# A change to a kernel

A Trainium2 kernel in raw Bass. Each change is traced through the code before it is run; then its result is given, and at the end why.

## The inputs

From the reference program:

~~~python
kernel_name = 'mk_decoder_preln_d1_seqx_r4_f8b758'
~~~

The reference program's inputs, by name, type and shape:

~~~text
x: float32 [16, 128, 256]
ctx_512: float32 [16, 128, 128]
L0_attn_w_qkv: float32 [3072, 256]
L0_attn_w_proj: float32 [256, 1024]
L0_attn_b_proj: float32 [256]
L0_xattn_Wq: float32 [256, 1024]
L0_xattn_Wk: float32 [128, 1024]
L0_xattn_Wv: float32 [128, 1024]
L0_xattn_Wo: float32 [1024, 256]
L0_xattn_bo: float32 [256]
L0_ffn_wi_w: float32 [1024, 256]
L0_ffn_wo_w: float32 [256, 1024]
L0_ffn_lora_As: float32 [8, 16, 256]
L0_ffn_lora_Bs: float32 [8, 1024, 16]
L0_ffn_top_k_indices: int32 [2]
L0_ffn_top_k_values: float32 [2]
~~~

## The kernel

This version passes the check below. Parts that the changes do not touch are left out, as marked.

~~~python
import numpy as np
import concourse.bass as bass
from concourse import mybir
from concourse.alu_op_type import AluOpType as ALU
F32 = mybir.dt.float32
F32R = mybir.dt.float32r
BF16 = mybir.dt.bfloat16
I16 = mybir.dt.int16
I32 = mybir.dt.int32
ACT = mybir.ActivationFunctionType
AX = mybir.AxisListType.X
P = 128
B, NT, D = 16, 128, 256
H, DH = 16, 64
E = H * DH
F = 1024
CTX = 128
RANK = 16
GB = 4
G = B // GB
TOK = GB * NT
KD = D // P
NP = H // 2
NF = F // P
NQ = 4
STEP = 256
QW = E // NQ
FIX = 4096.0
GROW = 1.0 + 2.0 ** -22
LOW = -(8.0 * FIX - 1.0)
# ... lines 31 to 42 left out
LAG = 3
def build(nc, x, ctxT, wqk, wv, wp, b_proj, wB, bo, wiT, wdT, lora_AT, lora_BT, top_i, top_v, out):
    place, mem = sbuf_map(nc)
    def sb(name, shape, dtype, at=None):
        return place(name, shape, dtype, at)[0]
    x_sb = sb("x_sb", [P, B, D], F32)
    region_a = mem["at"]
    wqk_hi = sb("wqk_hi", [P, NP, KD, 2, P], F32R)
    wqk_lo, wqk_at, _ = place("wqk_lo", [P, NP, KD, 2, P], F32R)
    wv_hi = sb("wv_hi", [P, NQ, KD, QW], F32R)
    wv_lo, wv_at, _ = place("wv_lo", [P, NQ, KD, QW], F32R)
    region_p = mem["at"]
    wp_hi = sb("wp_hi", [P, NP, D], F32R)
    wp_lo, wp_at, _ = place("wp_lo", [P, NP, D], F32R)
    region_b = mem["at"]
    wB_hi = sb("wB_hi", [P, 6, E], F32R)
    wB_lo, wB_at, _ = place("wB_lo", [P, 6, E], F32R)
    wqk_raw = sb("wqk_raw", [P, NP, KD, 2, P], F32, at=wqk_at)
    wv_raw = sb("wv_raw", [P, NQ, KD, QW], F32, at=wv_at)
    wp_raw = sb("wp_raw", [P, NP, D], F32, at=wp_at)
    wB_raw = sb("wB_raw", [P, 6, E], F32, at=wB_at)
    raw_b = sb("raw_b", [P, E], F32)
    xn = sb("xn", [P, GB, D], F32)
    xnT_hi = sb("xnT_hi", [P, KD, TOK], F32R)
    xnT_lo = sb("xnT_lo", [P, KD, TOK], F32R)
    v_sb = sb("v_sb", [P, GB, E], F32)
    q_sb = sb("q_sb", [P, 2, TOK], F32)
    k_sb = sb("k_sb", [P, 2, TOK], F32)
    e_sb = sb("e_sb", [P, 2, 8, NT], F32)
    p_int = sb("p_int", [P, 2, 8, NT], I16)
    s_sgn = sb("s_sgn", [P, 2, TOK], BF16)
    o_sgn = sb("o_sgn", [P, TOK], BF16)
    aT_sb = sb("aT_sb", [P, 8, NT], F32)
    oT_hi = sb("oT_hi", [P, TOK], F32R)
    oT_lo = sb("oT_lo", [P, TOK], F32R)
    sgn = sb("sgn", [P, 2, TOK], BF16)
    ri = sb("ri", [P, 2, TOK], I16)
# ... lines 80 to 86 stand in the diff
    bn_st = sb("bn_st", [P, GB, 6], F32)
    mv = sb("mv", [P, GB, 2], F32)
# ... lines 89 to 96 left out
    bias_b = sb("bias_b", [P, D], F32)
    growth = sb("growth", [P, 8], F32)
# ... lines 99 to 105 stand in the diff
    wd_lo, wd_at, nxt = place("wd_lo", [P, NF, D], F32R, at=nxt)
    p_f, _, nxt = place("p_f", [P, 2, 8, NT], F32, at=nxt)
    cT_raw, _, nxt = place("cT_raw", [P, TOK], F32, at=nxt)
    cT_hi, _, nxt = place("cT_hi", [P, TOK], F32R, at=nxt)
    cT_lo, _, nxt = place("cT_lo", [P, TOK], F32R, at=nxt)
    idx_sb, _, nxt = place("idx_sb", [1, 2], I32, at=nxt)
    assert nxt <= region_p
    wi_raw = sb("wi_raw", [P, KD, F], F32, at=wi_at)
    wd_raw = sb("wd_raw", [P, NF, D], F32, at=wd_at)
    lb1T, _, nxt = place("lb1T", [96, F], F32R, at=region_p)
    lb2T, _, nxt = place("lb2T", [96, F], F32R, at=nxt)
    laT_hi, _, nxt = place("laT_hi", [P, KD, P], F32R, at=nxt)
    laT_lo, _, nxt = place("laT_lo", [P, KD, P], F32R, at=nxt)
    lb_raw, _, nxt = place("lb_raw", [96, F], F32, at=nxt)
    la_raw, _, nxt = place("la_raw", [P, KD, 2 * RANK], F32, at=nxt)
    assert nxt <= region_b
    hid0, _, nxt = place("hid0", [P, 2, TOK], F32, at=region_b)
    relu1, _, nxt = place("relu1", [P, TOK], F32, at=nxt)
    hid, _, nxt = place("hid", [P, TOK], F32, at=nxt)
    lowT, _, nxt = place("lowT", [96, TOK], F32R, at=nxt)
    oT2_hi, _, nxt = place("oT2_hi", [P, TOK], F32R, at=nxt)
    oT2_lo, _, nxt = place("oT2_lo", [P, TOK], F32R, at=nxt)
# ... lines 128 to 130 left out
    banks = [nc.alloc_psum_tensor(f"bank{i}", [P, 512], F32) for i in range(8)]
    y_ps = banks[0:2]
    proj_ps = banks[2:4]
    s_ps = banks[4:6]
    t_ps = banks[6]
# ... lines 136 to 140 left out
    def sem(name):
        return nc.alloc_semaphore(name)
    ld_x = [None] + [sem(f"ld_x{g}") for g in range(1, G)]
    ld_x0 = [sem(f"ld_x0_{b}") for b in range(GB)]
    ld_qk = [sem(f"ld_qk{s}") for s in range(NP)]
    ld_v = [sem(f"ld_v{q}") for q in range(NQ)]
    lh_qk = [None] + [sem(f"lh_qk{s}") for s in range(1, NP)]
    lh_v = [None] + [sem(f"lh_v{q}") for q in range(1, NQ)]
    lh_wp, lh_wB, lh_wi, lh_wd = (sem(n) for n in ("lh_wp", "lh_wB", "lh_wi", "lh_wd"))
    ld_wp, ld_b, ld_bb, ld_top, out_done = (sem(n) for n in ("ld_wp", "ld_b", "ld_bb", "ld_top", "out_done"))
    ld_wB, ld_ctx, ld_idx = sem("ld_wB"), sem("ld_ctx"), sem("ld_idx")
    ld_wi, ld_wd, ld_la, ld_lb = (sem(n) for n in ("ld_wi", "ld_wd", "ld_la", "ld_lb"))
    g_warm = sem("g_warm")
    w0_hi, w0_lo, w_lo, wB_done, g_tick = sem("w0_hi"), sem("w0_lo"), sem("w_lo"), sem("wB_done"), sem("g_tick")
    b_chi, b_clo, b_blk, b_q, b_k, b_v = (
# ... lines 156 to 162 stand in the diff
    g_const, g_rstd, g_pow = sem("g_const"), sem("g_rstd"), sem("g_pow")
    idb = sem("idb")
    ln_bn, ln_mv, ln_xn, ln_T, ln_hi, ln_lo = (sem(n) for n in ("ln_bn", "ln_mv", "ln_xn", "ln_T", "ln_hi", "ln_lo"))
    g_veps = sem("g_veps")
    a_blk, a_sgn, a_ri, a_fx = sem("a_blk"), sem("a_sgn"), sem("a_ri"), sem("a_fx")
# ... lines 168 to 174 stand in the diff
        eng.wait_ge(s, value)
    LOW_ORDER = (("qk", 1), ("qk", 2), ("v", 1), ("qk", 3), ("qk", 4), ("v", 2), ("p", 0), ("qk", 5), ("p", 1),
# ... lines 177 to 188 left out
    wo_hi, wo_lo = (w[:, 4:6, :].rearrange("p a (t d) -> p (a t) d", d=D) for w in (wB_hi, wB_lo))
    with nc.Block() as block:
        @block.sync
        def _(sp):
            def load_x(g):
                sp.dma_start(x_sb[:, g * GB:(g + 1) * GB, :],
                             x[g * GB:(g + 1) * GB].rearrange("b p d -> p b d")).then_inc(ld_x[g], 16)
            for b in range(2):
                sp.dma_start(x_sb[:, b, :], x[b]).then_inc(ld_x0[b], 16)
# ... lines 198 to 208 left out
            sp.dma_start(bias_a[:, :], b_proj.partition_broadcast(P)).then_inc(ld_b, 16)
            for g in range(2, G):
                load_x(g)
            sp.dma_start(bias_b[:, :], bo.partition_broadcast(P)).then_inc(ld_bb, 16)
# ... lines 213 to 216 left out
            for g in range(G):
                wait(sp, b_clo, g)
                sp.dma_start(cT_raw[:, :], ctxT[:, g * TOK:(g + 1) * TOK]).then_inc(ld_ctx, 16)
                if g == 0:
                    sp.dma_start(wi_raw[:, :, :], wiT).then_inc(ld_wi, 16)
                    sp.dma_start(wd_raw[:, :, :], wdT).then_inc(ld_wd, 16)
                    sp.wait_ge(a_pj, NP * G)
                    sp.wait_ge(ld_idx, 16)
                    for k in range(2):
                        expert = sp.value_load(idx_sb[0:1, k:k + 1], min_val=0, max_val=lora_AT.shape[0] - 1)
                        sp.dma_start(la_raw[:, :, k * RANK:(k + 1) * RANK],
                                     lora_AT[bass.ds(expert, 1), :, :, :].rearrange("a p k r -> p (a k) r")).then_inc(ld_la, 16)
                        for j in range(3):
                            at = 32 * j + k * RANK
                            sp.dma_start(lb_raw[at:at + RANK, :],
                                         lora_BT[bass.ds(expert, 1), :, :].rearrange("a r f -> (a r) f")).then_inc(ld_lb, 16)
            for n in range(2 * G):
                sp.wait_ge(c_x, n + 1)
                sp.dma_start(out[2 * n:2 * n + 2].rearrange("b p d -> p b d"),
                             x_sb[:, 2 * n:2 * n + 2, :]).then_inc(out_done, 16)
            sp.wait_ge(out_done, 16 * 2 * G)
        @block.gpsimd
        def _(pool):
# ... lines 240 to 246 left out
            def minus_high(lo, raw, hi, width):
                for c in range(0, width, STEP):
                    last = nc.gpsimd.tensor_tensor(lo[:, c:c + STEP], raw[:, c:c + STEP], hi[:, c:c + STEP].bitcast(F32),
                                                   ALU.subtract)
                return last
            def make_low(kind, i):
                raw_in, hi_in = {"qk": (ld_qk, lh_qk), "v": (ld_v, lh_v), "p": ((ld_wp,) * 4, (lh_wp,) * 4)}[kind]
                pool.wait_ge(raw_in[i], 16)
# ... lines 255 to 261 stand in the diff
            nc.gpsimd.memset(units[:, 0:G, :], FIX * GROW).then_inc(g_const, 1)
            nc.gpsimd.memset(units[:, G:G + 1, :], 1.0).then_inc(g_const, 1)
# ... lines 264 to 266 left out
            def inv_std(n, scaled=False):
                wait(pool, ln_mv, n + 1)
                nc.gpsimd.sem_inc(g_tick, 1)
                nc.gpsimd.tensor_scalar(veps[:, :], mv[:, :, 1], EPS, None, ALU.add).then_inc(g_veps, 1)
                wait(pool, g_veps, n + 1)
                i = nc.gpsimd.tensor_tensor(rstd[:, :], veps[:, :], mhalf[:, :], ALU.pow)
                if scaled:
                    i.then_inc(g_pow, 1)
                    wait(pool, g_pow, n + 1)
                    i = nc.gpsimd.tensor_tensor(rstd[:, :], rstd[:, :],
                                                units[:, bass.ds(n, 1), :].rearrange("p a b -> p (a b)"), ALU.mult)
                i.then_inc(g_rstd, 1)
            def a_weights(n, half):
                wait(pool, a_rs, n + 1)
                wait(pool, a_p, n - 1)
                nc.gpsimd.tensor_tensor(rsc[:, half, :], rsum[:, half, :], growth[:, :], ALU.mult).then_inc(a_rsc, 1)
                wait(pool, a_T, n - 1)
                wait(pool, a_rsc, n + 1)
                nc.gpsimd.sem_inc(g_tick, 1)
                for t in range(8):
# ... lines 287 to 295 stand in the diff
                i.then_inc(a_x, 1)
# ... lines 297 to 308 stand in the diff
            for part in LOW_ORDER[0:6]:
                load_high(*part)
            pool.wait_ge(ln_xn, 1)
            for part in LOW_ORDER[0:3]:
                make_low(*part)
            for part in LOW_ORDER[6:9]:
                load_high(*part)
            for part in LOW_ORDER[3:5]:
                make_low(*part)
            nc.gpsimd.sem_inc(a_x, 2)
            for s in range(NP):
                a_slot(0, s, first=True)
                if s == 0:
                    for part in LOW_ORDER[9:]:
                        load_high(*part)
                if s < 4:
                    for part in LOW_ORDER[5 + (0, 3, 5, 7)[s]:5 + (3, 5, 7, 9)[s]]:
                        make_low(*part)
# ... lines 327 to 334 left out
            def b_weights(n, half):
                wait(pool, b_rs, n + 1)
                wait(pool, b_T, n - 1)
                nc.gpsimd.sem_inc(g_tick, 1)
# ... lines 339 to 351 stand in the diff
                    nc.gpsimd.dma_start(wi_hi[:, :, :], wiT).then_inc(lh_wi, 16)
                    nc.gpsimd.dma_start(wd_hi[:, :, :], wdT).then_inc(lh_wd, 16)
# ... lines 354 to 358 left out
                if s in (3, 4):
# ... lines 360 to 372 left out
                    minus_high(lo, raw, hi, 4 * D).then_inc(cw_lo, 1)
                if s == 5:
# ... lines 375 to 379 left out
                    for j in range(4):
                        i = nc.gpsimd.tensor_tensor(laT_lo[:, :, 32 * j:32 * j + 32], la_raw[:, :, :],
                                                    laT_hi[:, :, 32 * j:32 * j + 32].bitcast(F32), ALU.subtract)
                    i.then_inc(cw_lo, 1)
                if s in (6, 7):
# ... lines 385 to 389 left out
                    nc.gpsimd.tensor_scalar(lb_raw[:, :], lb_raw[:, :], lora_sign[:, 1 - k:2 - k], 0.0, ALU.mult,
                                            ALU.add).then_inc(g_lb, 1)
# ... lines 392 to 394 left out
                    nc.gpsimd.tensor_tensor(lbT[64:96, :], lb_raw[64:96, :], lbT[64:96, :].bitcast(F32),
                                            ALU.subtract).then_inc(g_lb, 1)
                    pool.wait_ge(g_lb, 5 + 3 * k)
            with pool.Fori(1, G) as g:
                for s in range(NP):
# ... lines 400 to 406 stand in the diff
                nc.gpsimd.tensor_tensor(xx, xx, near0[:, j, :], ALU.add).then_inc(b_x, 1)
            for g in range(G):
                inv_std(2 * G + g + 1)
        @block.tensor
        def _(pe):
            def split3(out_, w_pair, m_pair, first, last, **kw):
                (wh, wl), (mh, ml) = w_pair, m_pair
                pe.matmul(out_, wl, mh, start=first, stop=False, **kw)
# ... lines 415 to 422 stand in the diff
                prev_reads()
                for kt in range(KD):
                    for b in range(GB):
                        last = pe.transpose(proj_ps[kt][:, b * P:(b + 1) * P], xn[:, b, kt * P:(kt + 1) * P],
                                            ident[:, :])
# ... lines 428 to 439 stand in the diff
            def a_rows(g, s):
                m = 3 * s + 2
                a_block_free(g, m)
                for i in range(2):
                    b = 2 * (s % 2) + i
                    for kt in range(KD):
                        last = split3(proj_ps[m % 2][:, i * QW:(i + 1) * QW],
                                      [t[:, kt, b * P:(b + 1) * P] for t in (xnT_hi, xnT_lo)],
                                      [w[:, s // 2, kt, :] for w in (wv_hi, wv_lo)], i == 0 and kt == 0, kt == KD - 1,
                                      skip_group_check=True)
                last.then_inc(a_blk, 1)
            def a_transpose(n, half):
                wait(pe, a_p, n + 1)
                wait(pe, a_aT, n)
                for t in range(8):
                    last = pe.transpose(t_ps[:, t * 64:(t + 1) * 64].bitcast(BF16),
# ... lines 456 to 467 left out
            def project_out(n, p, ready, done, weights, y_free, batches=range(GB)):
# ... lines 469 to 471 left out
                for b in batches:
                    first = p == 0 and b % 2 == 0
                    last = split3(y_ps[b // 2][:, (b % 2) * D:(b % 2 + 1) * D],
# ... lines 475 to 489 left out
            def a_slot(g, s, first=False):
# ... lines 491 to 498 left out
                def project():
                    if not (first and s <= LAG):
# ... lines 501 to 503 left out
                        project_out(n - LAG - 1, p, a_olo, a_pj, (wp_hi, wp_lo), (a_z, 2 * g))
# ... lines 505 to 515 left out
                    gg = g if s >= LAG else g - 1
                    a_attend(n - LAG, p, BLOCKS * gg + 6 * (p // 2) + 6)
                if s == NP - 1:
# ... lines 519 to 524 stand in the diff
                a_slot(0, s, first=True)
            with pe.Fori(1, G) as g:
                for s in range(NP):
                    a_slot(g, s)
            pe.wait_ge(wB_done, 6)
            def b_block(g, s, what):
                if what == "q":
                    wait(pe, ln_lo, 2 * (G + g) + 2)
                    wait(pe, b_k, NP * g + s)
                    for kt in range(KD):
                        last = split3(one_ps[:, :], [w[kt][:, s * P:(s + 1) * P] for w in (wq_hi, wq_lo)],
                                      [t[:, kt, :] for t in (xnT_hi, xnT_lo)], kt == 0, kt == KD - 1)
# ... lines 537 to 551 left out
            def b_transpose(n, half):
                wait(pe, b_p, n + 1)
                if isinstance(n, int) and n == 0:
# ... lines 555 to 560 left out
            def b_attend(n, p, v_count):
                wait(pe, b_pT, n + 1)
                wait(pe, b_v, v_count)
                if isinstance(n, int) and n == 0:
# ... lines 565 to 572 left out
            def b_scores(g, n, s):
                wait(pe, b_q, n + 1)
                wait(pe, b_k, n + 1)
                if isinstance(n, int) and n == 0:
# ... lines 577 to 586 left out
            def b_slot(g, s, first=False, drain=False):
                n = NP * g + s
                lagged = not (first and s < LAG) and not (drain and s >= LAG)
                def transposes():
                    if first and s < LAG:
                        a_transpose(NP * G + s - LAG, (s - LAG) % 2)
                    if lagged:
                        if s == 0:
                            wait(pe, ln_lo, 2 * (G + g) + 2)
                        b_transpose(n - LAG, (s - LAG) % 2)
                def project(batches=range(GB)):
                    p = (s - LAG - 1) % NP
                    if first and s <= LAG:
                        project_out(NP * G + s - LAG - 1, p, a_olo, a_pj, (wp_hi, wp_lo), None, batches)
                    else:
                        project_out(n - LAG - 1, p, b_olo, b_pj, (wo_hi, wo_lo),
# ... lines 603 to 644 left out
            for s in range(LAG):
                b_slot(G, s, drain=True)
            def c_slot(g, s, first=False, drain=False):
# ... lines 648 to 665 left out
                if not (first and s < 3):
                    p = (s - 3) % NF
                    wait(pe, c_glo, n - 2)
                    if p == 0 and first:
                        wait(pe, b_z, 2 * G)
                    elif p == 0:
                        wait(pe, c_x, 2 * g)
                    for b in range(GB):
                        last = split3(y_ps[b // 2][:, (b % 2) * D:(b % 2 + 1) * D],
# ... lines 675 to 678 left out
                if s == 0 and not drain:
                    wait(pe, ln_lo, 2 * (2 * G + g) + 2)
# ... lines 681 to 684 left out
                    for kt in range(KD):
                        last = split3(low_ps[:, :], [w[:, kt, :] for w in (laT_hi, laT_lo)],
                                      [t[:, kt, :] for t in (xnT_hi, xnT_lo)], kt == 0, kt == KD - 1)
                    last.then_inc(c_t, 1)
                    if first:
                        b_slot(G, LAG, drain=True)
# ... lines 691 to 701 left out
        def _(act):
            for b in range(2, GB):
                nc.scalar.dma_start(x_sb[:, b, :], x[b]).then_inc(ld_x0[b], 16)
            nc.scalar.dma_start(wv_raw[:, 0, :, :], wv[:, 0, :, :]).then_inc(ld_v[0], 16)
            for kind, raw_in in (("qk", ld_qk[0]), ("v", ld_v[0])):
                act.wait_ge(raw_in, 16)
                raw, hi, _ = low_part(kind, 0)
                nc.scalar.copy(hi, raw).then_inc(w0_hi, 1)
            def xnT_high(n):
                for kt in range(KD):
                    wait(act, ln_T, 2 * n + kt + 1)
                    nc.scalar.copy(xnT_hi[:, kt, :], proj_ps[kt][:, :]).then_inc(ln_hi, 1)
# ... lines 714 to 717 left out
            def a_weightsT(n):
                wait(act, a_T, n + 1)
                wait(act, a_av, n)
                nc.scalar.activation(aT_sb[:, :, :].rearrange("p a t -> p (a t)"), t_ps[:, :].bitcast(I16),
                                     ACT.Copy, scale=GROW / FIX).then_inc(a_aT, 1)
            def a_exp(n, half, i):
# ... lines 724 to 727 left out
                for j in range(4):
                    t = 4 * i + j
                    last = nc.scalar.activation(e_sb[:, half, t, :], si[:, i, j * P:(j + 1) * P], ACT.Exp,
                                                scale=1.0 / FIX, accum_out=sums[:, t:t + 1])
# ... lines 732 to 735 left out
                nc.scalar.activation(o_sgn[:, :], o_ps[:, :], ACT.Sign).then_inc(a_osgn, 1)
            def a_out_high(n):
# ... lines 738 to 743 stand in the diff
                if lagged:
                    a_weightsT(n - LAG)
                sign_of(g, 3 * s)
# ... lines 747 to 752 stand in the diff
                if s == NP - 1:
                    xnT_high(g + 1)
# ... lines 755 to 758 left out
                for i in range(2):
                    wait(act, a_S, 2 * n + i + 1)
                    wait(act, a_si, 2 * n + i - 1)
                    nc.scalar.activation(s_sgn[:, i, :], s_ps[i][:, :], ACT.Sign).then_inc(a_ssgn, 1)
            xnT_high(0)
            for s in range(NP):
                a_slot(0, s, first=True)
            with act.Fori(1, G) as g:
                for s in range(NP):
                    a_slot(g, s)
            def b_slot(g, s, first=False, drain=False):
                n = NP * g + s
                lagged = not (first and s < LAG) and not (drain and s >= LAG)
                if not drain:
                    if s == 0:
                        wait(act, ld_ctx, 16 * (g + 1))
                        wait(act, b_blk, BLOCKS * g)
                        nc.scalar.copy(cT_hi[:, :], cT_raw[:, :]).then_inc(b_chi, 1)
                    if first and s == 0:
                        a_weightsT(NP * G - LAG)
                    wait(act, b_S, 2 * n - 2)
                    wait(act, b_blk, BLOCKS * g + 3 * s + 1)
                    if first and s < 2:
                        wait(act, a_S, 2 * (NP * G + s) - 2)
                    nc.scalar.copy(q_sb[:, s % 2, :], one_ps[:, :]).then_inc(b_q, 1)
                if first and 0 < s < LAG:
                    a_weightsT(NP * G + s - LAG)
                if first and s == 0:
                    a_exp(NP * G - 1, 1, 0)
                    a_exp(NP * G - 1, 1, 1)
                if (not (first and s == 0)) and not (drain and s >= 1):
                    if first and s in (1, 2):
                        wait(act, a_p, NP * G - 2 + s)
                    wait(act, b_p, n - 2)
                    wait(act, b_rs, n - 1)
                    for hh in range(2):
                        wait(act, b_nm, 2 * n - 1 + hh)
                        for t in range(GB * hh, GB * hh + GB):
                            last = nc.scalar.activation(e_sb[:, (s - 1) % 2, t, :], s_ps[hh][:, (t % 4) * P:(t % 4 + 1) * P], ACT.Exp,
# ... lines 798 to 803 stand in the diff
                    a_out_sign(NP * G + s - LAG)
                    a_out_high(NP * G + s - LAG)
                if lagged:
                    wait(act, b_av, n - LAG + 1)
                    if first and s == LAG:
                        wait(act, a_pj, NP * G)
                    wait(act, b_pj, n - LAG)
                    nc.scalar.copy(oT_hi[:, :], o_ps[:, :]).then_inc(b_ohi, 1)
            for s in range(NP):
                b_slot(0, s, first=True)
            with act.Fori(1, G) as g:
                for s in range(NP):
                    b_slot(g, s)
            for s in range(LAG):
                b_slot(G, s, drain=True)
            def c_slot(g, s, first=False, drain=False):
# ... lines 820 to 825 left out
                    wait(act, c_g, n - 1)
                    nc.scalar.activation(relu1[:, :], up_ps[p % 4][:, :], ACT.Relu).then_inc(c_r1, 1)
                if s == 0 and not drain:
                    wait(act, c_t, g + 1)
                    nc.scalar.copy(lowT[:, :], low_ps[0:96, :]).then_inc(c_thi, 1)
                if not (first and s < 1) and not (drain and s >= 1):
                    wait(act, c_g, n)
                    if first and s == 1:
                        wait(act, b_pj, NP * G)
                    wait(act, c_dn, n - 2)
                    nc.scalar.copy(tile_hi[p % 2][:, :], hid[:, :]).then_inc(c_ghi, 1)
# ... lines 837 to 843 left out
        def _(dve):
            V = nc.vector
            def norm_stats(n, g, batches=range(GB)):
                for b in batches:
                    i = V.bn_stats(bn_st[:, b, :], x_sb[:, bass.ds(g * GB + b, 1), :].rearrange("p a d -> p (a d)"))
                if GB - 1 in batches:
                    i.then_inc(ln_bn, 1)
            def add_rows(gp, j, z, done):
                xx = x_sb[:, bass.ds(gp * GB + 2 * j, 2), :].rearrange("p a d -> p (a d)")
                V.tensor_tensor(xx, xx, z, ALU.add).then_inc(done, 1)
            def norm_moments():
                for b in range(GB):
                    i = V.bn_aggr(mv[:, b, :], bn_st[:, b, :])
                i.then_inc(ln_mv, 1)
            def norm_apply(n, g, T_count, batches=range(GB)):
                wait(dve, T_count[0], T_count[1])
                wait(dve, g_rstd, n + 1)
                for b in batches:
                    i = V.tensor_scalar(xn[:, b, :], x_sb[:, bass.ds(g * GB + b, 1), :].rearrange("p a d -> p (a d)"),
                                        mv[:, b, 0:1], rstd[:, b:b + 1], ALU.subtract, ALU.mult)
                if GB - 1 in batches:
                    i.then_inc(ln_xn, 1)
            for b in range(GB):
                dve.wait_ge(ld_x0[b], 16)
                norm_stats(0, 0, (b,))
# ... lines 869 to 872 left out
            V.tensor_tensor(lo, raw, hi.bitcast(F32), ALU.subtract).then_inc(w0_lo, 1)
            norm_apply(0, 0, (ln_T, 0))
            dve.wait_ge(g_const, 6)
            V.tensor_copy(ident_b[:, :], ident[:, :]).then_inc(idb, 1)
            def xnT_low(n):
                for kt in range(KD):
                    wait(dve, ln_hi, 2 * n + kt + 1)
                    V.tensor_tensor(xnT_lo[:, kt, :], proj_ps[kt][:, :], xnT_hi[:, kt, :].bitcast(F32),
                                    ALU.subtract).then_inc(ln_lo, 1)
            def to_int(g, m):
                wait(dve, a_sgn, BLOCKS * g + m + 1)
                wait(dve, a_fx, BLOCKS * g + m - 1)
                V.scalar_tensor_tensor(ri[:, m % 2, :], sgn[:, m % 2, :], -0.5, proj_ps[m % 2][:, :],
                                       ALU.mult, ALU.add).then_inc(a_ri, 1)
            def clipped(g, m, dst, src, scale):
                wait(dve, a_ri, BLOCKS * g + m + 1)
                V.tensor_scalar(dst, src, LOW, scale, ALU.max, ALU.mult).then_inc(a_fx, 1)
            def qk(g, s, n):
# ... lines 891 to 894 left out
                clipped(g, m, q_sb[:, s % 2, :], ri[:, m % 2, :], GROW / (FIX * DH ** 0.5))
# ... lines 896 to 900 left out
            def a_out(n):
                wait(dve, a_osgn, n + 1)
                wait(dve, a_olo, n)
                V.scalar_tensor_tensor(oi[:, :], o_sgn[:, :], -0.5, o_ps[:, :], ALU.mult, ALU.add).then_inc(a_oi, 1)
            def a_out_low(n):
                wait(dve, a_pj, n)
                wait(dve, a_ohi, n + 1)
                V.tensor_tensor(oT_lo[:, :], oi[:, :], oT_hi[:, :].bitcast(F32), ALU.subtract).then_inc(a_olo, 1)
            def a_recip(n, half):
# ... lines 910 to 955 stand in the diff
                between_groups(g, s, first)
                to_int(g, 3 * s + 2)
# ... lines 958 to 963 left out
                    xnT_low(g + 1)
                if not (first and s == 0):
# ... lines 966 to 973 stand in the diff
                                           ALU.add).then_inc(a_si, 1)
                for i in range(2):
                    wait(dve, a_si, 2 * n + i + 1)
                    V.tensor_scalar(si[:, i, :], si[:, i, :], LOW, None, ALU.max).then_inc(a_clip, 1)
            dve.wait_ge(w0_hi, 2)
            raw, hi, lo = low_part("v", 0)
            V.tensor_tensor(lo, raw, hi.bitcast(F32), ALU.subtract).then_inc(w0_lo, 1)
            xnT_low(0)
            for s in range(NP):
                a_slot(0, s, first=True)
# ... lines 984 to 990 stand in the diff
            def b_k_rows(g, s):
                n = NP * g + s
                if isinstance(n, int) and n < 2:
# ... lines 994 to 996 left out
                V.tensor_copy(k_sb[:, s % 2, :], one_ps[:, :]).then_inc(b_k, 1)
            def b_slot(g, s, first=False, drain=False):
                n = NP * g + s
                lagged = not (first and s < LAG) and not (drain and s >= LAG)
                if not drain:
                    if s == 0:
                        wait(dve, b_chi, g + 1)
# ... lines 1004 to 1013 stand in the diff
                        half = slice(GB * hh, GB * hh + GB)
                        V.reduce_max(mx[:, half], s_ps[hh][:, :].rearrange("p (a t) -> p a t", a=GB), AX).then_inc(b_mx, 1)
                    for hh in range(2):
                        half = slice(GB * hh, GB * hh + GB)
                        wait(dve, b_mx, 2 * n - 1 + hh)
                        V.tensor_scalar(neg_max[:, half], mx[:, half], -DH ** -0.5, None, ALU.mult).then_inc(b_nm, 1)
                if lagged:
# ... lines 1021 to 1024 left out
                    for hh in range(2):
                        i = V.tensor_copy(aT_sb[:, GB * hh:GB * hh + GB, :].rearrange("p a t -> p (a t)"),
# ... lines 1027 to 1030 left out
                if not drain:
                    if first:
                        wait(dve, a_av, v_free(G, s))
                    else:
                        wait(dve, b_av, v_free(g, s))
                    b_v_rows(g, s)
# ... lines 1037 to 1044 stand in the diff
                        wait(dve, a_rsc, NP * G - 2 + s)
                    wait(dve, b_p, n - 2)
                    V.reciprocal(rsum[:, (s - 1) % 2, :], sums[:, :]).then_inc(b_rs, 1)
# ... lines 1048 to 1050 left out
                    a_out(NP * G + s - LAG)
                    a_out_low(NP * G + s - LAG)
# ... lines 1053 to 1077 stand in the diff
                for s in range(NP):
                    b_slot(g, s)
            dve.wait_ge(ld_top, 16)
            for s in range(LAG):
                b_slot(G, s, drain=True)
            def c_slot(g, s, first=False, drain=False):
# ... lines 1084 to 1091 left out
                if not (first and s < 2) and not (drain and s >= 2):
                    p = (s - 2) % NF
                    wait(dve, c_ghi, n - 1)
                    V.tensor_tensor(tile_lo[p % 2][:, :], hid[:, :], tile_hi[p % 2][:, :].bitcast(F32),
                                    ALU.subtract).then_inc(c_glo, 1)
                if s == NF - 1:
                    xnT_low(2 * G + g + 1)
                if not (first and s < 1) and not (drain and s >= 1):
# ... lines 1100 to 1102 left out
                    V.scalar_tensor_tensor(hid[:, :], relu1[:, :], top_sb[:, 1:2], hid0[:, p % 2, :], ALU.mult,
                                           ALU.add).then_inc(c_g, 1)
                if not drain and s == 0:
                    wait(dve, c_thi, g + 1)
                    V.tensor_tensor(lowT[32:64, :], low_ps[32:64, :], lowT[32:64, :].bitcast(F32),
                                    ALU.subtract).then_inc(c_tlo, 1)
                    c_expert0(g, s, n)
                if first and s == 0:
                    b_slot(G, LAG, drain=True)
                if s == 2 and not first:
                    wait(dve, c_dn, NF * g)
                    for j in range(2):
                        add_rows(g - 1, j, y_ps[j][:, :], c_x)
                if not drain and s in (0, 1):
                    norm_stats(2 * G + g + 1, (g + 1) % G, (0, 1) if s == 0 else (2, 3))
                if not drain and s in (4, 5):
                    norm_apply(2 * G + g + 1, (g + 1) % G, (ln_T, 2 * (2 * G + g) + 2), (0, 1) if s == 4 else (2, 3))
                if first and s == NF - 1:
                    wait(dve, b_x, 2 * G)
            def c_expert0(g, s, n):
                wait(dve, c_u, n + 1)
                wait(dve, c_g, n - 1)
                V.tensor_scalar(hid0[:, s % 2, :], up_ps[s % 4][:, :], 0.0, top_sb[:, 0:1], ALU.max,
                                ALU.mult).then_inc(c_g0, 1)
# ... lines 1127 to 1136 left out
def kernel(**inputs):
# ... lines 1138 to 1142 left out
    laid_out = {
# ... lines 1144 to 1147 left out
        "wp": given["L0_attn_w_proj"].reshape(D, NP, P).transpose(2, 1, 0),
        "b_proj": given["L0_attn_b_proj"],
        "wB": np.concatenate([given["L0_xattn_Wq"].reshape(KD, P, E).transpose(1, 0, 2),
                              given["L0_xattn_Wk"][:, None, :], given["L0_xattn_Wv"][:, None, :],
                              given["L0_xattn_Wo"].reshape(NP, P, D).transpose(1, 0, 2).reshape(P, 2, E)], axis=1),
        "bo": given["L0_xattn_bo"],
        "wiT": given["L0_ffn_wi_w"].reshape(F, KD, P).transpose(2, 1, 0),
        "wdT": given["L0_ffn_wo_w"].reshape(D, NF, P).transpose(2, 1, 0),
# ... lines 1156 to 1165 left out
    out = nc.dram_tensor("out", (B, NT, D), F32, kind="ExternalOutput").ap()
# ... lines 1167 to 1169 left out
~~~

## The check

Each version is built for the chip and then run in the instruction-level simulator with its race detector on. The run must end, and the outputs must be finite and agree with the reference within bounds. A version can fail by a data race, a semaphore race, a deadlock, NaN or inf, wrong values, a read of memory that it has not written, or a refusal by the build. The simulator fills memory that was never written with NaN and refuses most reads of bytes that still belong to an earlier tile. The race detector takes semaphore waits and drains, with what follows from them, as order. Queue order serves between TensorE's matmuls and transposes, except in the row-tile case below; on another engine it does not order a compute instruction's write after an earlier compute instruction's read, whatever the distance. It also counts as data races, when nothing orders them, two engines on one PSUM bank and 32-partition quadrant, reads included; two matmuls from different row tiles of one tiling mode into one bank and quadrant; and two Pool instructions in which different Q7 cores both read or both write the same 16 partitions, the cores being counted from each operand's start partition. A wait on an engine's compute instruction covers its earlier compute instructions. Most reads of SBUF or PSUM bytes last written under another tensor's name are refused, padding included.

## Change 1, to the kernel above

~~~diff
--- before.py
+++ after.py
@@ -80,7 +80,7 @@
     near0 = sb("near0", [P, 2, TOK], F32)
     si = sb("si", [P, 2, TOK], I16)
     oi = sb("oi", [P, TOK], I16)
-    zi = sb("zi", [P, TOK], I16)
+    zi = sb("zi", [P, 2, TOK], I16)
     ident = sb("ident", [P, P], F32)
     ident_b = sb("ident_b", [P, P], BF16)
     bias_a = sb("bias_a", [P, D], F32)
@@ -99,7 +99,6 @@
     units = sb("units", [P, G + 1, GB], F32)
     lora_sign = sb("lora_sign", [96, 2], F32)
     top_sb = sb("top_sb", [P, 2], F32)
-    warm = sb("warm", [P, 512], BF16)
     wi_hi, _, nxt = place("wi_hi", [P, KD, F], F32R, at=region_a)
     wi_lo, wi_at, nxt = place("wi_lo", [P, KD, F], F32R, at=nxt)
     wd_hi, _, nxt = place("wd_hi", [P, NF, D], F32R, at=nxt)
@@ -156,7 +155,7 @@
         sem(n) for n in ("b_chi", "b_clo", "b_blk", "b_q", "b_k", "b_v"))
     b_S, b_mx, b_nm, b_e, b_rs, b_p, b_T = (sem(n) for n in ("b_S", "b_mx", "b_nm", "b_e", "b_rs", "b_p", "b_T"))
     b_pT, b_av, b_ohi, b_olo, b_pj = (sem(n) for n in ("b_pT", "b_av", "b_ohi", "b_olo", "b_pj"))
-    b_z, b_x = sem("b_z"), sem("b_x")
+    b_z, b_xb, b_x = sem("b_z"), sem("b_xb"), sem("b_x")
     g_la, g_lb, cw_lo = sem("g_la"), sem("g_lb"), sem("cw_lo")
     c_t, c_thi, c_tlo, c_u, c_u2 = (sem(n) for n in ("c_t", "c_thi", "c_tlo", "c_u", "c_u2"))
     c_g0, c_r1, c_g, c_ghi, c_glo, c_dn, c_x = (sem(n) for n in ("c_g0", "c_r1", "c_g", "c_ghi", "c_glo", "c_dn", "c_x"))
@@ -168,7 +167,8 @@
     a_S, a_ssgn, a_si, a_clip, a_e = (sem(n) for n in ("a_S", "a_ssgn", "a_si", "a_clip", "a_e"))
     a_rs, a_rsc, a_p, a_T, a_aT = (sem(n) for n in ("a_rs", "a_rsc", "a_p", "a_T", "a_aT"))
     a_av, a_osgn, a_oi, a_ohi, a_olo, a_pj = (sem(n) for n in ("a_av", "a_osgn", "a_oi", "a_ohi", "a_olo", "a_pj"))
-    a_z, a_zn, a_zi, a_zf, a_x = (sem(n) for n in ("a_z", "a_zn", "a_zi", "a_zf", "a_x"))
+    a_z, a_zb, a_zn, a_zi, a_zf, a_x = (sem(n) for n in ("a_z", "a_zb", "a_zn", "a_zi", "a_zf", "a_x"))
+    g_bias = sem("g_bias")
     def wait(eng, s, value):
         if isinstance(value, int) and value <= 0:
             return
@@ -255,7 +255,7 @@
                 pool.wait_ge(hi_in[i], 16)
                 raw, hi, lo = low_part(kind, i)
                 minus_high(lo, raw, hi, 512).then_inc(w_lo, 1)
-            nc.gpsimd.memset(warm[:, :], 0.0).then_inc(g_warm, 1)
+            nc.gpsimd.memset(s_sgn[:, 0, :], 0.0).then_inc(g_warm, 1)
             nc.gpsimd.memset(ident[:, :], 0.0).then_inc(g_const, 1)
             nc.gpsimd.memset(mhalf[:, :], -0.5).then_inc(g_const, 1)
             nc.gpsimd.memset(growth[:, :], FIX * GROW).then_inc(g_const, 1)
@@ -287,9 +287,24 @@
                     i = nc.gpsimd.tensor_scalar(p_int[:, half, t, :], e_sb[:, half, t, :], rsc[:, half, t:t + 1], -0.5,
                                                 ALU.mult, ALU.add)
                 i.then_inc(a_p, 1)
+            def a_biased(g, j):
+                count = 2 * (g - 1) + j + 1
+                wait(pool, a_z, count)
+                nc.gpsimd.sem_inc(g_tick, 1)
+                for b in range(2):
+                    z = raw_b[:, j * TOK + b * D:j * TOK + (b + 1) * D]
+                    i = nc.gpsimd.tensor_tensor(z, z, bias_a[:, :], ALU.add)
+                i.then_inc(a_zb, 1)
+                wait(pool, a_zb, count)
+                nc.gpsimd.tensor_scalar(near0[:, j, :], raw_b[:, j * TOK:(j + 1) * TOK], 0.5, -0.5, ALU.min,
+                                        ALU.max).then_inc(a_zn, 1)
             def a_add_rows(g, j):
-                wait(pool, a_zf, 2 * (g - 1) + j + 1)
+                count = 2 * (g - 1) + j + 1
+                wait(pool, a_zi, count)
                 nc.gpsimd.sem_inc(g_tick, 1)
+                nc.gpsimd.tensor_scalar(raw_b[:, j * TOK:(j + 1) * TOK], zi[:, j, :], LOW, 1.0 / FIX, ALU.max,
+                                        ALU.mult).then_inc(a_zf, 1)
+                wait(pool, a_zf, count)
                 for b in range(2):
                     xx = x_sb[:, bass.ds((g - 1) * GB + 2 * j + b, 1), :].rearrange("p a d -> p (a d)")
                     i = nc.gpsimd.tensor_tensor(xx, xx, raw_b[:, j * TOK + b * D:j * TOK + (b + 1) * D], ALU.add)
@@ -297,12 +312,18 @@
             def a_slot(g, s, first=False):
                 if not (first and s == 0):
                     a_weights(NP * g + s - 1, (s - 1) % 2)
-                if not first and s in (6, 7):
-                    a_add_rows(g, s - 6)
-                if s == 2:
+                if s == 4:
                     inv_std(g + 1, scaled=True)
-                if not first and s in (3, 6):
-                    chunk = 2 * (g - 1) + (s - 3) // 3
+                if first and s == 5:
+                    pool.wait_ge(ld_b, 16)
+                    nc.gpsimd.tensor_scalar(bias_a[:, :], bias_a[:, :], FIX, 0.0, ALU.mult, ALU.add).then_inc(g_bias, 1)
+                    pool.wait_ge(g_bias, 1)
+                if not first and s in (3, 4):
+                    a_biased(g, s - 3)
+                if not first and s in (5, 6):
+                    a_add_rows(g, s - 5)
+                if not first and s in (0, 1):
+                    chunk = 2 * (g - 1) + s
                     raw, hi, lo = (w[:, bass.ds(chunk, 1), :].rearrange("p a e -> p (a e)") for w in (wB_raw, wB_hi, wB_lo))
                     minus_high(lo, raw, hi, E).then_inc(wB_done, 1)
             inv_std(0, scaled=True)
@@ -339,13 +360,37 @@
                 for t in range(8):
                     i = nc.gpsimd.tensor_scalar(p_f[:, half, t, :], e_sb[:, half, t, :], rsum[:, half, t:t + 1], 0.0, ALU.mult, ALU.add)
                 i.then_inc(b_p, 1)
+            def b_add_bias(g, j):
+                if j == 0:
+                    wait(pool, ln_xn, G + g + 1)
+                    if isinstance(g, int):
+                        pool.wait_ge(ld_bb, 16)
+                nc.gpsimd.sem_inc(g_tick, 1)
+                for b in range(2):
+                    xx = x_sb[:, bass.ds(g * GB + 2 * j + b, 1), :].rearrange("p a d -> p (a d)")
+                    i = nc.gpsimd.tensor_tensor(xx, xx, bias_b[:, :], ALU.add)
+                i.then_inc(b_xb, 1)
+            def b_add_rows(g, j):
+                wait(pool, b_z, 2 * (g - 1) + j + 1)
+                wait(pool, b_xb, 2 * g)
+                nc.gpsimd.sem_inc(g_tick, 1)
+                for b in range(2):
+                    xx = x_sb[:, bass.ds((g - 1) * GB + 2 * j + b, 1), :].rearrange("p a d -> p (a d)")
+                    i = nc.gpsimd.tensor_tensor(xx, xx, near0[:, j, b * D:(b + 1) * D], ALU.add)
+                i.then_inc(b_x, 1)
             def b_slot(g, s, first=False):
-                if first and s in (6, 7):
-                    a_add_rows(G, s - 6)
                 if not (first and s == 0):
                     b_weights(NP * g + s - 1, (s - 1) % 2)
+                if first and s in (3, 4):
+                    a_biased(G, s - 3)
+                if first and s in (5, 6):
+                    a_add_rows(G, s - 5)
                 if s == 4:
                     inv_std(G + g + 1)
+                if s in (0, 1):
+                    b_add_bias(g, s)
+                if not first and s in (4, 5):
+                    b_add_rows(g, s - 4)
             for s in range(NP):
                 b_slot(0, s, first=True)
                 if s == 0:
@@ -400,7 +445,7 @@
                     b_slot(g, s)
             b_weights(NP * G - 1, 1)
             pool.wait_ge(b_z, 2 * G)
-            pool.wait_ge(b_x, 2 * G - 2)
+            pool.wait_ge(b_xb, 2 * G)
             nc.gpsimd.sem_inc(g_tick, 1)
             for j in range(2):
                 xx = x_sb[:, (G - 1) * GB + 2 * j:(G - 1) * GB + 2 * j + 2, :].rearrange("p a d -> p (a d)")
@@ -415,8 +460,10 @@
                 pe.matmul(out_, wh, ml, start=False, stop=False, **kw)
                 return pe.matmul(out_, wh, mh, start=False, stop=last, **kw)
             pe.wait_ge(g_warm, 1)
-            for _ in range(20):
-                pe.matmul(t_ps[:, :], warm[:, 0:P], warm[:, :], start=True, stop=True)
+            def keep_busy(count):
+                for _ in range(count):
+                    pe.matmul(t_ps[:, :], s_sgn[:, 0, 0:P], s_sgn[:, 0, :], start=True, stop=True)
+            keep_busy(26)
             pe.wait_ge(g_const, 6)
             def normed_T(n, prev_reads):
                 wait(pe, ln_xn, n + 1)
@@ -428,12 +475,14 @@
                     last.then_inc(ln_T, 1)
             def a_block_free(g, m):
                 if m < 2:
-                    wait(pe, ln_lo, 2 * g + 2)
+                    wait(pe, ln_lo, 2 * g + 1 + m)
                 else:
                     wait(pe, a_ri, BLOCKS * g + m - 1)
             def a_block(g, m, weights):
                 a_block_free(g, m)
                 for kt in range(KD):
+                    if m == 0 and kt == 1:
+                        wait(pe, ln_lo, 2 * g + 2)
                     last = split3(proj_ps[m % 2][:, :], [w[:, kt, :] for w in weights],
                                   [t[:, kt, :] for t in (xnT_hi, xnT_lo)], kt == 0, kt == KD - 1)
                 last.then_inc(a_blk, 1)
@@ -519,6 +568,7 @@
                     normed_T(g + 1, lambda: wait(pe, a_ri, BLOCKS * (g + 1)))
                 a_scores(n, s, BLOCKS * g + 3 * s + 2)
             normed_T(0, lambda: None)
+            keep_busy(5)
             pe.wait_ge(w0_lo, 1)
             pe.wait_ge(idb, 1)
             for s in range(NP):
@@ -738,6 +788,11 @@
                 wait(act, a_oi, n + 1)
                 wait(act, a_pj, n)
                 nc.scalar.copy(oT_hi[:, :], oi[:, :]).then_inc(a_ohi, 1)
+            def a_y_out(g):
+                wait(act, a_pj, NP * g)
+                wait(act, a_x, 2 * g)
+                for j in range(2):
+                    nc.scalar.copy(raw_b[:, j * TOK:(j + 1) * TOK], y_ps[j][:, :]).then_inc(a_z, 1)
             def a_slot(g, s, first=False):
                 n = NP * g + s
                 lagged = not (first and s < LAG)
@@ -747,6 +802,8 @@
                 sign_of(g, 3 * s + 1)
                 if not (first and s == 0):
                     a_exp(n - 1, (s - 1) % 2, 0)
+                if s == LAG and not first:
+                    a_y_out(g)
                 sign_of(g, 3 * s + 2)
                 if lagged:
                     a_out_sign(n - LAG)
@@ -798,6 +855,12 @@
                                                         bias=neg_max[:, t:t + 1], scale=DH ** -0.5,
                                                         accum_out=sums[:, t:t + 1])
                     last.then_inc(b_e, 1)
+                if first and s == LAG:
+                    a_y_out(G)
+                if s == LAG and not first:
+                    wait(act, b_pj, NP * g)
+                    for j in range(2):
+                        nc.scalar.copy(near0[:, j, :], y_ps[j][:, :]).then_inc(b_z, 1)
                 if s == NP - 1 and not drain:
                     xnT_high(G + g + 1)
                 if first and s < LAG:
@@ -910,46 +973,28 @@
                 wait(dve, a_e, 2 * n + 2)
                 wait(dve, a_rsc, n - 1)
                 V.reciprocal(rsum[:, half, :], sums[:, :]).then_inc(a_rs, 1)
-            def y_out(g):
-                wait(dve, a_pj, NP * g)
-                wait(dve, a_x, 2 * g)
-                bias = bias_a[:, :].rearrange("p (a d) -> p a d", a=1).broadcast_to([P, 2, D])
-                for j in range(2):
-                    V.tensor_tensor(raw_b[:, j * TOK:(j + 1) * TOK].rearrange("p (a d) -> p a d", a=2),
-                                    y_ps[j][:, :].rearrange("p (a d) -> p a d", a=2), bias, ALU.add).then_inc(a_z, 1)
-            def fix_y(g, j, part):
-                z, near = raw_b[:, j * TOK:(j + 1) * TOK], near0[:, j, :]
+            def round_y(g, j):
                 count = 2 * (g - 1) + j + 1
-                if part == 0:
-                    wait(dve, a_z, count)
-                    V.tensor_scalar(near, z, 0.5, -0.5, ALU.min, ALU.max).then_inc(a_zn, 1)
-                    wait(dve, a_zn, count)
-                    wait(dve, a_zf, count - 1)
-                    V.scalar_tensor_tensor(zi[:, :], z, GROW, near, ALU.mult, ALU.subtract).then_inc(a_zi, 1)
-                else:
-                    wait(dve, a_zi, count)
-                    V.tensor_scalar(z, zi[:, :], LOW, 1.0 / FIX, ALU.max, ALU.mult).then_inc(a_zf, 1)
+                wait(dve, a_zn, count)
+                V.scalar_tensor_tensor(zi[:, j, :], raw_b[:, j * TOK:(j + 1) * TOK], GROW, near0[:, j, :], ALU.mult,
+                                       ALU.subtract).then_inc(a_zi, 1)
             def between_groups(g, s, first):
-                if s == 1:
-                    norm_stats(g + 1, (g + 1) % G)
-                if s == 2:
+                if s in (2, 3):
+                    norm_stats(g + 1, (g + 1) % G, (0, 1) if s == 2 else (2, 3))
+                if s == 4:
                     norm_moments()
-                if not first:
-                    for slot, j, part in ((4, 0, 0), (5, 0, 1), (6, 1, 0), (7, 1, 1)):
-                        if s == slot:
-                            fix_y(g, j, part)
-                if s in (4, 5):
-                    norm_apply(g + 1, (g + 1) % G, (ln_T, 2 * g + 2), (0, 1) if s == 4 else (2, 3))
+                if s in (5, 6):
+                    norm_apply(g + 1, (g + 1) % G, (ln_T, 2 * g + 2), (0, 1) if s == 5 else (2, 3))
+                if not first and s in (4, 6):
+                    round_y(g, (s - 4) // 2)
             def a_slot(g, s, first=False):
                 n = NP * g + s
                 lagged = not (first and s < LAG)
-                if s == 2:
+                if s == 4:
                     wait(dve, ln_bn, g + 2)
                 qk(g, s, n)
-                if first and s == 1:
-                    dve.wait_ge(ld_b, 16)
+                if first and s == 2:
                     dve.wait_ge(ld_x[1], 16)
-                    V.tensor_scalar(bias_a[:, :], bias_a[:, :], FIX, None, ALU.mult).then_inc(idb, 1)
                 if first and s == NP - 1:
                     for loaded in ld_x[2:]:
                         dve.wait_ge(loaded, 16)
@@ -966,8 +1011,6 @@
                     a_recip(n - 1, (s - 1) % 2)
                 if lagged:
                     a_out_low(n - LAG)
-                if s == LAG and not first:
-                    y_out(g)
                 for i in range(2):
                     wait(dve, a_ssgn, 2 * n + i + 1)
                     V.scalar_tensor_tensor(si[:, i, :], s_sgn[:, i, :], -0.5, s_ps[i][:, :], ALU.mult,
@@ -984,7 +1027,6 @@
             with dve.Fori(1, G) as g:
                 for s in range(NP):
                     a_slot(g, s)
-            dve.wait_ge(ld_bb, 16)
             def b_v_rows(g, s):
                 wait(dve, b_blk, BLOCKS * g + 3 * s + 2)
                 V.tensor_copy(v_rows(s), one_ps[:, :].rearrange("p (a c) -> p a c", a=2)).then_inc(b_v, 1)
@@ -1004,10 +1046,8 @@
                         V.tensor_tensor(cT_lo[:, :], cT_raw[:, :], cT_hi[:, :].bitcast(F32), ALU.subtract).then_inc(b_clo, 1)
                     if s == 4:
                         wait(dve, ln_bn, G + g + 2)
-                if first:
-                    for slot, j, part in ((4, 0, 0), (5, 0, 1), (6, 1, 0), (7, 1, 1)):
-                        if s == slot:
-                            fix_y(G, j, part)
+                if first and s in (4, 6):
+                    round_y(G, (s - 4) // 2)
                 if (not (first and s == 0)) and not (drain and s >= 1):
                     for hh in range(2):
                         wait(dve, b_S, 2 * n - 1 + hh)
@@ -1037,8 +1077,6 @@
                     b_k_rows(g, s)
                 if first and s == 0:
                     a_recip(NP * G - 1, 1)
-                if first and s == LAG:
-                    y_out(G)
                 if (not (first and s == 0)) and not (drain and s >= 1):
                     wait(dve, b_e, n)
                     if first and s in (1, 2):
@@ -1053,25 +1091,14 @@
                 if lagged:
                     wait(dve, b_ohi, n - LAG + 1)
                     V.tensor_tensor(oT_lo[:, :], o_ps[:, :], oT_hi[:, :].bitcast(F32), ALU.subtract).then_inc(b_olo, 1)
-                if s == LAG and not first:
-                    wait(dve, b_pj, NP * g)
-                    bias = bias_b[:, :].rearrange("p (a d) -> p a d", a=1).broadcast_to([P, 2, D])
-                    for j in range(2):
-                        V.tensor_tensor(near0[:, j, :].rearrange("p (a d) -> p a d", a=2),
-                                        y_ps[j][:, :].rearrange("p (a d) -> p a d", a=2), bias, ALU.add).then_inc(b_z, 1)
-                if not first:
-                    for j in range(2):
-                        if s == 4 + j and not drain:
-                            wait(dve, b_z, 2 * g)
-                            if j == 1:
-                                wait(dve, b_x, 2 * g - 1)
-                            add_rows(g - 1, j, near0[:, j, :], b_x)
                 if not drain and s in (1, 3):
                     norm_stats(G + g + 1, (g + 1) % G, (0, 1) if s == 1 else (2, 3))
                 if not drain and s in (5, 6):
                     norm_apply(G + g + 1, (g + 1) % G, (ln_T, 2 * (G + g) + 2), (0, 1) if s == 5 else (2, 3))
                 if first and s == 7:
                     wait(dve, a_x, 2 * G + 2)
+                if not first and not drain and s == 7:
+                    wait(dve, b_x, 2 * g)
             for s in range(NP):
                 b_slot(0, s, first=True)
             with dve.Fori(1, G) as g:
~~~

### Trace

1. The hunks in order.
 - `zi` grows to [P,2,TOK]. `warm` goes and `s_sgn[:,0,:]` takes its place. New semaphores are `b_xb`, `a_zb`, `g_bias`.
 - Pool gains `a_biased` (raw_b, near0; a_z, a_zb, a_zn), a longer `a_add_rows` (a_zi, a_zf, a_x), the bias_a scaling, `b_add_bias` (b_xb) and `b_add_rows` (b_x). The wB split moves to slots 0 and 1, and `inv_std` to slot 4.
 - PE gets `keep_busy(26)` and `keep_busy(5)` into t_ps, and finer `ln_lo` waits.
 - ACT gains `a_y_out` (y_ps to raw_b, a_z) and, in `b_slot`, y_ps to near0 with b_z.
 - DVE loses y_out, the first and last stages of fix_y, the bias scaling, the b_z copies and the b_x adds. It keeps `round_y`, moves the norm work to later slots, and waits `b_x` at slot 7.

2. Is `s_sgn[:,0,:]` written before PE reads it, and free before ACT rewrites it? Pool's memset carries `g_warm` and PE waits 1. ACT's Sign write follows `wait(act, a_S, 2*n+i+1)`. That increment sits on PE after both keep_busy calls, and a wait on an engine's compute instruction covers its earlier compute instructions. Operands are bf16, [128,128] by [128,512], one bank of output. Closed.

3. Finer `ln_lo`: for g=0, m=0 waits 1, so the DVE read of proj_ps[0] is over and xnT_lo[0] exists. At kt=1, `wait(pe, ln_lo, 2 * g + 2)` covers xnT_lo[1]. Block m=1 waits 2 before it overwrites proj_ps[1]. Nothing is exposed.

4. Chain for raw_b at g=1. ACT at s=3 waits a_pj>=8 and a_x>=2 (met by `sem_inc(a_x, 2)`), then posts a_z=1,2. Pool at s=3 waits a_z 1, adds bias in place, posts a_zb=1, writes near0, posts a_zn=1. DVE at s=4 waits a_zn 1, writes zi[:,0], posts a_zi=1. Pool at s=5 waits it, writes raw_b, a_zf=1, adds to x_sb, a_x=3. At s=6, j=1 gives a_x=4, and group 2's ACT copy waits 4. DVE's raw_b read precedes a_zi, which precedes a_x, so the rewrite is ordered. For g=G the same calls stand in the first b group: `a_y_out(G)` at s=LAG, a_biased at 3 and 4, rows at 5 and 6; DVE's `wait(dve, a_x, 2 * G + 2)` gets 10. Counts agree.

5. Could ACT waiting a_pj in mid-slot form a cycle? Projection 8g-1 needs a_olo from DVE's slot 2, which needs ACT's slot 2 work. The order inside PE's slot is partly left out; the printed attend dependency at s=3 asks for blocks through m=5, already past. No cycle shows.

6. bias_a: Pool waits ld_b, scales, and waits g_bias before the first use at g=1. The old second `idb` increment disappears, and the printed `idb` wait asks for 1. The wB chunks are 2(g-1)+s for g=1..3, that is 0..5, giving wB_done=6. Where Pool waits for the wB loads is in left-out lines.

7. Moved norms: DVE waits that went with y_out included a_x. DVE reads group 0's x_sb at g=3, s=2; its a_zn waits at g=2 cover Pool's earlier a_x adds of g=1. bn_st rewrite after bn_aggr's read runs through ln_mv, Pool, g_rstd and back to DVE. norm_apply at 5 and 6 precedes PE's use at slot 7. Sound.

8. b phase on Pool. b_add_bias(0,0) waits ln_xn 5, the count after norm_apply(4), so DVE's reads of group 0 are done. b_xb reaches 2(g+1); rows of g wait 2g, so the biased rows have landed. DVE's slot-7 `wait(dve, b_x, 2 * g)` gives 2, 4, 6. It also orders Pool's near0 reads before ACT's next near0 write, by way of later b_olo, PE and b_pj. Closed for g=1..3.

9. How many b_z increments exist? The only printed producer is now ACT's
 `if s == LAG and not first:` / `wait(act, b_pj, NP * g)` / two copies with `then_inc(b_z, 1)`.
 The first group (g=0) gives none. The Fori gives g=1,2,3, two each, so 6. The last pair needs `b_slot(G, LAG, drain=True)` on ACT. The drain loop is `for s in range(LAG): b_slot(G, s, drain=True)`, so s=0,1,2, and never 3.

10. On DVE and PE that call sits inside c_slot (`if first and s == 0: b_slot(G, LAG, drain=True)` and `if first: b_slot(G, LAG, drain=True)`). Is there one on ACT? Before the change ACT's `b_slot(G, 3, drain=True)` did nothing: lagged is False, exp is off for drain with s>=1, and the other branches need first or not drain. It had no reason to be called. Printed c_slot parts on ACT contain no such call.

11. ACT's left-out lines are 820-825 and 837-843. Printed code after the first gap uses `n` and `p` inside a conditional, and needs a wait for up_ps. DVE's `xnT_low(2 * G + g + 1)` needs an ACT `xnT_high` in c_slot too. That is n, the condition, p, the wait and two lines for xnT_high: six lines. The second gap must hold the first loop (2), the Fori (3), a drain call and the block decorator: seven. No room for the extra call is apparent, and the diff adds none there. The lines themselves are not visible, so this is an inference from count.

12. Consequence: b_z stops at 6. Pool stands at `pool.wait_ge(b_z, 2 * G)`, 8. PE stands at `wait(pe, b_z, 2 * G)` in the first c_slot with p==0, s=3. Pool's last x_sb adds never run, so DVE's `wait(dve, b_x, 2 * G)` stays short also. Nothing else can raise b_z: DVE's old copies at drain slot LAG are the removed block.

13. Remaining places: ACT reads of y_ps against PE writes are held by a_pj or b_pj before, and a_z after; the b-phase y_free argument is left out. Pool touches only SBUF, and all its operands start at partition 0. zi grows 1 KiB and warm frees 1 KiB, so space is level.

14. Weighing: the data chains of steps 4 to 8 hold. The missing fourth b_z pair is certain on every schedule if ACT's c_slot lacks the call, as the line count indicates. The forecast is that the kernel hangs at the start of the third phase, with PE and Pool waiting for b_z to reach 8.

Verdict before the run: it deadlocks (chance of passing: 14 in 100).

### Result

The version deadlocked.

~~~text
DeadlockException: Deadlock detected!
simulate(): machine quiescent with 41 timeline(s) still parked — deadlock:
  core 0 I-1118: parked on SemWait { wait: SyncWait { sync_type: semaphore, id: 169, ant_name: Some("b_z"), wait_mode: sem_ge_imm, wait_value: Some(8), wait_reg: None }, receive_overhead_ns: 8 }
  core 0 I-204: parked on SemWait { wait: SyncWait { sync_type: semaphore, id: 186, ant_name: Some("c_x"), wait_mode: sem_ge_imm, wait_value: Some(1), wait_reg: None }, receive_overhead_ns: 0 }
  core 0 I-3628: parked on SemWait { wait: SyncWait { sync_type: semaphore, id: 169, ant_name: Some("b_z"), wait_mode: sem_ge_imm, wait_value: Some(8), wait_reg: None }, receive_overhead_ns: 29 }
~~~

## Trying a fix

Step 12 found this: I-1118 and I-3628 are parked on `b_z` at 8, whose copies stop at 6 by step 9's count; I-204's `c_x` wait for 1 follows. The repair must run ACT's `b_slot(G, LAG, drain=True)` once, as PE and DVE do in their c_slot.

~~~diff
--- before.py
+++ after.py
@@ -892,4 +892,6 @@
                     wait(act, c_t, g + 1)
                     nc.scalar.copy(lowT[:, :], low_ps[0:96, :]).then_inc(c_thi, 1)
+                if first and s == 0:
+                    b_slot(G, LAG, drain=True)
                 if not (first and s < 1) and not (drain and s >= 1):
                     wait(act, c_g, n)
~~~

The call waits for `b_pj` 32 and adds two increments, so `b_z` reaches 8. PE posts that projection right after `c_t`, and ACT posts `c_thi` first, so no cycle shows. The last `near0` readers are ordered through `b_x` 6, DVE, `b_olo` and `b_pj`. All other branches of that ACT call are off. The remaining risk is a race or wrong value in the third phase that the deadlock hid, or an order in left-out lines. Chance of passing: 86 in 100.

The patched version passed the check.

The run confirms that one ACT call supplies the missing `b_z` pair, and the check finds no second fault behind the deadlock; the patched version was not run on a chip. The patch cures the fault and keeps the whole change. In exchange, ACT waits for `b_pj` 32 in the first `c_slot`, before its slot 1 work. The forecast's "PE posts that projection right after `c_t`" leans partly on left-out lines. DVE's drain call is now empty and harmless.

## Why change 1 failed

A wait for 8 with 6 increments never ends; this follows from the code and the message. Before the change, DVE's `b_slot(G, LAG, drain=True)` in its first `c_slot` supplied the fourth pair. That call still stands, but the block it ran is gone. A chip would hang as well (not run): the Trainium skill's page on debugging hangs lists unsatisfiable semaphore waits as a cause.

The trace in hindsight. Steps 9 and 12 decided it. Step 13's remark that all Pool operands start at partition 0 holds only for the instructions that the change adds: the untouched Pool subtraction on `lbT[64:96, :]` starts at 64. Step 11 rested on counting how many lines the two ACT gaps must hold; the deadlock, and the pass once the call was added, settle that ACT had no fourth call. The remark on PE's order in step 5 and the closing remark on y_free in step 13 also leaned on left-out lines; the patched version's pass shows no fault there.

To carry over. When a semaphore's producer moves to another engine, recount its increments over the first, looped and drain calls that the new engine really makes, including calls made from a later phase's slot, against every constant that waits on it.
